# PE-side ordering of the control-logit matmuls on a PSUM bank shared with the gate rows

A Trainium2 kernel in raw Bass, reviewed for correctness before it was run.

## The reference

~~~python
import numpy as np
import jax
import jax.numpy as jnp
def _softmax(x, axis=-1):
    return jax.nn.softmax(x, axis=axis)
def _gelu(x):
    return jax.nn.gelu(x, approximate=True)
def _silu(x):
    return jax.nn.silu(x)
def _sigmoid(x):
    return jax.nn.sigmoid(x)
def _layernorm(x, axis=-1, eps=1e-5):
    m = jnp.mean(x, axis=axis, keepdims=True)
    v = jnp.var(x, axis=axis, keepdims=True)
    return (x - m) / jnp.sqrt(v + eps)
def _scatter_add(tgt, idx, src, axis=0):
    return tgt.at[idx].add(src)
def _segment_sum(src, seg, n):
    return jax.ops.segment_sum(src, seg, n)
kernel_name = 'mk_conv_preact_d1_conv_nchw512_abde29'
def setup_inputs(seed: int = 0):
    np.random.seed(seed)
    _w = jnp.asarray
    def _rec_inputs():
        import jax
        import jax.numpy as jnp
        _gk = jax.random.key(seed)
        x = -8.268e-05 + 0.9999 * jax.random.normal(jax.random.fold_in(_gk, 1), (32, 512, 56, 56), jnp.float32)
        return x
    x = _rec_inputs()
    def _L0_conv_setup():
        import jax, jax.numpy as jnp
        import numpy as np
        B, C, H, W = (32, 512, 56, 56)
        key = jax.random.key(seed)
        k1, k2, k3 = jax.random.split(key, 3)
        x = jax.random.normal(k1, (B, C, H, W), dtype=jnp.float32)
        scale = 1.0 / np.sqrt(C)
        W1 = jax.random.normal(k2, (C, C), dtype=jnp.float32) * scale
        W3 = jax.random.normal(k3, (C, C), dtype=jnp.float32) * scale
        return {'x': x, 'W1': W1, 'W3': W3}
    _L0_conv_all = _L0_conv_setup()
    _L0_conv_in = {k: v for k, v in _L0_conv_all.items() if k in ('W1', 'W3', )}
    del _L0_conv_all
    return {
        "x": x,
        "L0_conv_W1": _L0_conv_in["W1"],
        "L0_conv_W3": _L0_conv_in["W3"],
    }
def reference(x, L0_conv_W1, L0_conv_W3):
    import jax
    import jax.numpy as jnp
    def _L0_conv_ref(x, W1, W3):
        import jax, jax.numpy as jnp
        import numpy as np
        B, C, H, W = (32, 512, 56, 56)
        x = jax.nn.relu(x)
        avg_region = jnp.mean(x, axis=(2, 3), keepdims=True)
        peak_region = jnp.max(x, axis=(2, 3), keepdims=True)
        x = jnp.where(peak_region - avg_region < 0.5, 0.0, x)
        cmax = jnp.max(x, axis=1, keepdims=True)
        cmean = jnp.mean(x, axis=1, keepdims=True)
        bb = 1.0 - jnp.exp(-jnp.abs(cmax - cmean))
        x = bb * x
        x_max = jnp.max(x, axis=(2, 3), keepdims=True)
        pooled = jnp.mean(x, axis=(2, 3))
        control1 = jax.nn.sigmoid(pooled @ W1.T)[:, :, None, None]
        control3 = jax.nn.relu(pooled @ W3.T)
        control3 = jnp.where(control3 < 1.0, 1.2, control3)[:, :, None, None]
        thres = control1 * control3 * x_max
        return jnp.where(x < thres, 0.0, x)
    def _gn(v, G=32, eps=1e-5):
        B_, C_, H_, W_ = v.shape
        g = v.reshape(B_, G, C_ // G, H_, W_)
        m = jnp.mean(g, axis=(2, 3, 4), keepdims=True)
        s = jnp.var(g, axis=(2, 3, 4), keepdims=True)
        return ((g - m) / jnp.sqrt(s + eps)).reshape(v.shape)
    def _ln_c(v, eps=1e-6):
        m = jnp.mean(v, axis=1, keepdims=True)
        s = jnp.var(v, axis=1, keepdims=True)
        return (v - m) / jnp.sqrt(s + eps)
    def _ln_t(v, eps=1e-5):
        m = jnp.mean(v, axis=-1, keepdims=True)
        s = jnp.var(v, axis=-1, keepdims=True)
        return (v - m) / jnp.sqrt(s + eps)
    def _to_tokens(v):
        B_, C_, H_, W_ = v.shape
        return v.reshape(B_, C_, H_ * W_).transpose(0, 2, 1)
    def _from_tokens(t, like):
        B_, C_, H_, W_ = like.shape
        return t.transpose(0, 2, 1).reshape(B_, C_, H_, W_)
    x = x + _L0_conv_ref(_gn(x), L0_conv_W1, L0_conv_W3)
    return x
_drawn_inputs = setup_inputs
def setup_inputs(seed=0):
    import zlib
    import numpy as np
    out = dict(_drawn_inputs(seed))
    spreads = {}
    factors = {'L0_conv_W3': 7.162}
    for name, (base, spread) in spreads.items():
        noise = np.random.default_rng([zlib.crc32(name.encode()), seed]).standard_normal(out[name].shape)
        drawn = base * np.exp(spread * noise) if base else spread * noise
        out[name] = jnp.asarray(drawn.astype(out[name].dtype))
    for name, factor in factors.items():
        out[name] = (out[name] * factor).astype(out[name].dtype)
    return out
~~~

## The kernel before

This version failed with a data race:

~~~text
PsumBankConflict: PSUM bank conflict (core 0): PE WRITE(ps_gate) and the earlier DVE READ(ps_gate) both use PSUM bank 5, partitions 0-31, and nothing orders them: the earlier instruction is DVE instruction #2160 and engine PE is only synchronized with DVE instructions through #2153. Two engines may not access one 2048-byte PSUM bank within the same 32-partition quadrant at the same time, reads included and whether or not their bytes overlap (here partitions 0-127 on DVE and 0-127 on PE): the bank is one single-ported RAM per partition and the hardware does not arbitrate. On trn2 the NEFF runs to completion and NRT reports TRAINIUM_NC_ERROR_TYPE_PSUM_COLLISION (NRT_EXEC_COMPLETED_WITH_ERR, code 1004), a colliding read can return corrupted data and a colliding Activation or DVE write is mostly dropped; measured for every pairing of a PE write, an Activation read or write and a DVE read or write in one block, clean across quadrants and across banks. Order the two with a semaphore wait, or put them on different banks. (neuron-cc's scheduler fences such pairs, in a pass concourse does not run; Tile serializes the accesses to each PSUM bank.)
[cut]
~~~

~~~python
from contextlib import ExitStack
import concourse.bass as bass
from concourse import mybir
F32 = mybir.dt.float32
BF16 = mybir.dt.bfloat16
I32 = mybir.dt.int32
ALU = mybir.AluOpType
ACT = mybir.ActivationFunctionType
AX = mybir.AxisListType
P = 128
GROUPS = 32
GN_EPS = 1e-5
PEAK_MARGIN = 0.5
CONTROL_FLOOR = 1.0
CONTROL_DEFAULT = 1.2
SUBSET = 96
XCHUNK = 112
XR = 3
IN_PLACE = (0, 1)
KEPT_X = (2, 3)
LOAD_ORDER = (2, 0, 1, 3)
RELU_ORDER = (0, 1, 2, 3)
KEEP_ORDER = (0, 1, 2, 3)
class Steps:
    def __init__(self, eng, sem):
        self.eng, self.sem, self.done = eng, sem, 0
    def step(self, ins):
        self.done += 1
        ins.then_inc(self.sem, 1)
    def wait(self, back=0):
        if self.done > back:
            self.eng.wait_ge(self.sem, self.done - back)
def gated_sparsifier(nc, x, w1, w3, out):
    B, C, H, W = x.shape
    HW = H * W
    T = C // P
    HALF = HW // 2
    PER_GROUP = C // GROUPS
    NBLK = -(-HW // P)
    LAST_W = HW - P * (NBLK - 1)
    NT = -(-NBLK // 2)
    NX = HW // XCHUNK
    GROUP_T = (0, 3, 6, 9, NT)
    NG = len(GROUP_T) - 1
    GBLK = [min(2 * t, NBLK) for t in GROUP_T]
    GPIX = [min(P * b, HW) for b in GBLK]
    GMAX = max(GPIX[g + 1] - GPIX[g] for g in range(NG))
    SUMS = ((0, 2), (2, 3), (3, 4))
    NS = len(SUMS)
    assert T == 4 and NBLK == 25 and LAST_W == 64 and NX * XCHUNK == HW and NX % 4 == 0 and GMAX == 832
    x_tiles = x.rearrange("b (t p) h w -> b p t (h w)", p=P)
    out_tiles = out.rearrange("b (t p) h w -> b p t (h w)", p=P)
    with ExitStack() as ctx:
        def sb(name, shape, dt=F32):
            return ctx.enter_context(nc.sbuf_tensor(name, shape, dt))
        def ps(name, shape):
            return ctx.enter_context(nc.psum_tensor(name, shape, F32))
        def sem(name):
            return ctx.enter_context(nc.semaphore(name))
        xs = sb("xs", [P, XR, T, HW])
        rs = sb("rs", [P, 2, len(KEPT_X), HW])
        wt = sb("wt", [P, 2, T, C])
        junk = sb("junk", [P, HW], BF16)
        ident = sb("ident", [P, P])
        group_avg = sb("group_avg", [P, P])
        group_pick = sb("group_pick", [P, P])
        group_of = sb("group_of", [P, 8])
        row_group = sb("row_group", [P, 8])
        row_tile = sb("row_tile", [P, T])
        sel = sb("sel", [P, T, 32])
        chan_avg = sb("chan_avg", [P, 1])
        ones = sb("ones", [P, 1])
        zeros = sb("zeros", [P, P])
        half_neg = sb("half_neg", [P, T])
        squares = sb("squares", [P, T + 1])
        row_sum = sb("row_sum", [P, 1])
        row_mean = sb("row_mean", [P, T])
        gst = sb("gst", [P, 2, T])
        gsq = sb("gsq", [P, T])
        gvar = sb("gvar", [P, T])
        geps = sb("geps", [P, T])
        rstd = sb("rstd", [P, T])
        mrs = sb("mrs", [P, T])
        shift = sb("shift", [P, T])
        rsum = sb("rsum", [P, T])
        peak = sb("peak", [P, T])
        margin = sb("margin", [P, T])
        fails = sb("fails", [P, T])
        flag = sb("flag", [1, 1], I32)
        fpeak = sb("fpeak", [P, T])
        fmargin = sb("fmargin", [P, T])
        fkeep = sb("fkeep", [P, T])
        cmax = sb("cmax", [P, NBLK])
        means = sb("means", [P, NBLK])
        diff = sb("diff", [P, NBLK])
        absd = sb("absd", [P, NBLK])
        expd = sb("expd", [P, NBLK])
        bb = sb("bb", [P, NBLK])
        ymax_parts = sb("ymax_parts", [P, T, NG])
        ymax = sb("ymax", [P, T])
        pooled = sb("pooled", [P, T, NS])
        logits = sb("logits", [P, 2 * T])
        exp_neg = sb("exp_neg", [P, T])
        den = sb("den", [P, T])
        control1 = sb("control1", [P, T])
        c3_high = sb("c3_high", [P, T])
        c3_low = sb("c3_low", [P, T])
        control3 = sb("control3", [P, T])
        control = sb("control", [P, T])
        thres = sb("thres", [P, T])
        ps_turn = ps("ps_turn", [P, 2, 2, 512])
        ps_gate = ps("ps_gate", [P, 2, 1024])
        small0 = ps_gate[:, 0, GMAX:1024]
        small1 = ps_gate[:, 1, GMAX:1024]
        ps_means = small0[:, 0:NBLK]
        ps_logits = small0[:, 32:32 + 2 * T * NS].rearrange("p (o j) -> p o j", j=NS)
        ps_count = small0[0:1, 64:65]
        ps_group = small1[:, 0:2 * T].rearrange("p (a t) -> p a t", t=T)
        ps_rowsum = small1[:, 32:32 + XCHUNK]
        x_loaded = [[[sem(f"x_loaded_{p}_{t}_{h}") for h in range(2)] for t in range(T)] for p in range(XR)]
        x_stored = [[[sem(f"x_stored_{p}_{t}_{h}") for h in range(2)] for t in range(T)] for p in range(XR)]
        x_added = [[[sem(f"x_added_{p}_{t}_{h}") for h in range(2)] for t in range(len(IN_PLACE))]
                   for p in range(XR)]
        w_loaded = [sem("w1_loaded"), sem("w3_loaded")]
        pool_const = sem("pool_const")
        ident_ready = sem("ident_ready")
        const_step = sem("const_step")
        consts_ready = sem("consts_ready")
        w_turned = sem("w_turned")
        wt_ready = sem("wt_ready")
        act_step = sem("act_step")
        dve_step = sem("dve_step")
        pool_step = sem("pool_step")
        mask_step = sem("mask_step")
        sx_summed = sem("sx_summed")
        squared = sem("squared")
        row_mean_ready = sem("row_mean_ready")
        group_sums = sem("group_sums")
        group_copied = sem("group_copied")
        affine_ready = sem("affine_ready")
        relu_done = sem("relu_done")
        fails_ready = sem("fails_ready")
        count_ready = sem("count_ready")
        flag_ready = sem("flag_ready")
        r_final = sem("r_final")
        t_filled = sem("t_filled")
        t_read = sem("t_read")
        means_mm = sem("means_mm")
        means_ready = sem("means_ready")
        diffed = sem("diffed")
        bb_ready = sem("bb_ready")
        bb_rows = sem("bb_rows")
        gated = sem("gated")
        pooled_ready = sem("pooled_ready")
        logits_mm = sem("logits_mm")
        logits_ready = sem("logits_ready")
        exp_neg_ready = sem("exp_neg_ready")
        kept = sem("kept")
        added = sem("added")
        added_last = sem("added_last")
        def x_tile(s, t):
            return xs[:, s % XR, t, :]
        def r_tile(s, t):
            if t in IN_PLACE:
                return x_tile(s, t)
            return rs[:, s % 2, t - KEPT_X[0], :]
        def half(tile, h):
            return tile[:, HALF * h:HALF * (h + 1)]
        def dram_half(tiles, s, t, h):
            return tiles[s:s + 1, :, t, HALF * h:HALF * (h + 1)].rearrange("b p f -> (b p) f")
        def wait_loaded(eng, s, t):
            for h in range(2):
                eng.wait_ge(x_loaded[s % XR][t][h], 16 * (s // XR + 1))
        def gpix(tile, g, upto=None):
            return tile[:, GPIX[g]:GPIX[g + 1 if upto is None else upto]]
        block = ctx.enter_context(nc.Block())
        @block.sync
        def _(sp):
            def load(s, t, h, src=None):
                if s >= XR:
                    sp.wait_ge(x_stored[s % XR][t][h], 16 * (s // XR))
                sp.dma_start(half(x_tile(s, t), h), dram_half(x_tiles, s if src is None else src, t, h)
                             ).then_inc(x_loaded[s % XR][t][h], 16)
            def store(s, t, h):
                if s == B - 1:
                    sp.wait_ge(added_last, 2 * KEEP_ORDER.index(t) + h + 1)
                elif t in IN_PLACE:
                    sp.wait_ge(x_added[s % XR][t][h], 16 * (s // XR + 1))
                else:
                    sp.wait_ge(added, 4 * s + 2 * (t - KEPT_X[0]) + h + 1)
                sp.dma_start(dram_half(out_tiles, s, t, h), half(x_tile(s, t), h)
                             ).then_inc(x_stored[s % XR][t][h], 16)
            for t in LOAD_ORDER:
                for h in range(2):
                    load(0, t, h)
            for m, w in enumerate((w1, w3)):
                sp.dma_start(rs[:, 1, m, 0:T * C].rearrange("p (k c) -> p k c", k=T),
                             w.rearrange("(k p) c -> p k c", p=P)).then_inc(w_loaded[m], 16)
            for s in range(1, XR):
                for t in LOAD_ORDER:
                    for h in range(2):
                        load(s, t, h)
            for s in range(B - 1):
                nxt = s + XR
                def reload(t, h):
                    if nxt < B:
                        load(nxt, t, h)
                    elif nxt == B and t in IN_PLACE:
                        load(B, t, h, src=B - 1)
                store(s, 2, 0)
                store(s, 0, 0)
                store(s, 0, 1)
                store(s, 2, 1)
                store(s, 1, 0)
                store(s, 1, 1)
                reload(2, 0)
                store(s, 3, 0)
                reload(0, 0)
                reload(0, 1)
                reload(2, 1)
                store(s, 3, 1)
                reload(1, 0)
                reload(1, 1)
                reload(3, 0)
                reload(3, 1)
            for t in KEEP_ORDER:
                for h in range(2):
                    store(B - 1, t, h)
            for p in range(XR):
                for t in range(T):
                    for h in range(2):
                        sp.wait_ge(x_stored[p][t][h], 16 * ((B - 1 - p) // XR + 1))
        @block.tensor
        def _(pe):
            def turn(s, i):
                n = NT * s + i
                if n >= 2:
                    pe.wait_ge(t_read, n - 1)
                for b in range(2 * i, min(2 * i + 2, NBLK)):
                    w = min(P, HW - P * b)
                    for t in range(T):
                        mm = pe.transpose(ps_turn[0:w, n % 2, b - 2 * i, P * t:P * (t + 1)],
                                          r_tile(s, t)[:, P * b:P * b + w], ident[:, :])
                mm.then_inc(t_filled, 1)
            def channel_means(s, first, last):
                for b in range(first, last):
                    w = min(P, HW - P * b)
                    for t in range(T):
                        mm = pe.matmul(ps_means[0:w, b:b + 1], r_tile(s, t)[:, P * b:P * b + w], chan_avg[:, :],
                                       start=(t == 0), stop=(t == T - 1))
                if last == NBLK:
                    mm.then_inc(means_mm, 1)
            def spread(s, g):
                n = NG * s + g
                if n >= 2:
                    pe.wait_ge(gated, T * (n - 1))
                pe.wait_ge(bb_ready, n + 1)
                for b in range(GBLK[g], GBLK[g + 1]):
                    w = min(P, HW - P * b)
                    first = P * (b - GBLK[g])
                    mm = pe.matmul(ps_gate[:, g % 2, first:first + w], bb[0:w, b:b + 1].to_broadcast([w, P]),
                                   ident[0:w, 0:w], start=True, stop=True)
                mm.then_inc(bb_rows, 1)
            def sum_x(s):
                for n, t in enumerate(LOAD_ORDER):
                    wait_loaded(pe, s, t)
                    for c in range(NX):
                        k = c % 4
                        mm = pe.matmul(ps_rowsum[32 * k:32 * k + 32, :], sel[:, t, :],
                                       x_tile(s, t)[:, XCHUNK * c:XCHUNK * (c + 1)],
                                       start=(n == 0 and c < 4), stop=(n == T - 1 and c >= NX - 4),
                                       skip_group_check=True, tile_position=(0, 32 * k))
                mm.then_inc(sx_summed, 1)
            def group_stats(s):
                pe.wait_ge(row_mean_ready, s + 1)
                pe.matmul(ps_group[:, 0, :], group_pick[:, :], row_mean[:, :], start=True, stop=True)
                pe.wait_ge(squared, (T + 1) * (s + 1))
                first = LOAD_ORDER[0]
                pe.matmul(ps_group[:, 1, :], group_avg[:, :], squares[:, 0:T], start=True, stop=False,
                          skip_group_check=True)
                pe.matmul(ps_group[:, 1, first:first + 1], group_avg[:, :], squares[:, T:T + 1],
                          start=False, stop=True, skip_group_check=True).then_inc(group_sums, 1)
            def count_fails(s):
                pe.wait_ge(fails_ready, s + 1)
                for t in range(T):
                    mm = pe.matmul(ps_count, fails[:, t:t + 1], ones[:, :], start=(t == 0), stop=(t == T - 1))
                mm.then_inc(count_ready, 1)
            def control_logits(s):
                pe.matmul(ps_logits, zeros[:, :], zeros[:, 0:2 * T * NS].rearrange("p (o j) -> p o j", j=NS),
                          start=True, stop=False, skip_group_check=True)
                for k in range(T):
                    pe.wait_ge(pooled_ready, NS * T * s + T * (NS - 1) + k + 1)
                    for m in range(2):
                        for o in range(T):
                            mm = pe.matmul(ps_logits[:, T * m + o, :], wt[:, m, k, P * o:P * (o + 1)],
                                           pooled[:, k, :], start=False, stop=(k == T - 1),
                                           skip_group_check=True)
                mm.then_inc(logits_mm, 1)
            pe.wait_ge(consts_ready, 1)
            pe.wait_ge(ident_ready, 1)
            sum_x(0)
            group_stats(0)
            for m in range(2):
                pe.wait_ge(w_loaded[m], 16)
                for k in range(T):
                    n = T * m + k
                    if n >= 4:
                        pe.wait_ge(wt_ready, n - 3)
                    for c in range(T):
                        mm = pe.transpose(ps_turn[:, n // 2 % 2, n % 2, P * c:P * (c + 1)],
                                          rs[:, 1, m, C * c + P * k:C * c + P * (k + 1)], ident[:, :])
                    mm.then_inc(w_turned, 1)
            pe.wait_ge(wt_ready, 2 * T)
            count_fails(0)
            for s in range(B):
                pe.wait_ge(r_final, s + 1)
                turn(s, 0)
                turn(s, 1)
                if s > 0:
                    control_logits(s - 1)
                    pe.wait_ge(logits_ready, s)
                turn(s, 2)
                turn(s, 3)
                turn(s, 4)
                if s + 1 < B:
                    sum_x(s + 1)
                channel_means(s, 0, GBLK[2])
                if s + 1 < B:
                    group_stats(s + 1)
                channel_means(s, GBLK[2], NBLK)
                turn(s, 5)
                spread(s, 0)
                turn(s, 6)
                turn(s, 7)
                spread(s, 1)
                turn(s, 8)
                turn(s, 9)
                turn(s, 10)
                turn(s, 11)
                turn(s, 12)
                spread(s, 2)
                spread(s, 3)
                if s + 1 < B:
                    count_fails(s + 1)
            control_logits(B - 1)
        @block.scalar
        def _(act):
            steps = Steps(act, act_step)
            junk_step = Steps(act, squared)
            def square(s, t, cols, part):
                n = cols.stop - cols.start
                junk_step.wait()
                ins = act.activation(junk[:, 0:n], x_tile(s, t)[:, cols], ACT.Square, scale=float(HW) ** -0.5,
                                     accum_out=squares[:, part:part + 1])
                junk_step.step(ins)
            def square_first(s, h):
                t = LOAD_ORDER[0]
                act.wait_ge(x_loaded[s % XR][t][h], 16 * (s // XR + 1))
                square(s, t, slice(HALF * h, HALF * (h + 1)), t if h == 0 else T)
            def square_tile(s, n):
                t = LOAD_ORDER[n]
                wait_loaded(act, s, t)
                square(s, t, slice(0, HW), t)
            def row_means(s):
                act.wait_ge(sx_summed, s + 1)
                junk_step.wait()
                steps.step(act.activation(junk[:, 0:XCHUNK], ps_rowsum, ACT.Identity,
                                          scale=1.0 / (PER_GROUP * HW), accum_out=row_sum[:, :]))
                steps.wait()
                act.activation(row_mean[:, :], row_tile[:, :], ACT.Identity, scale=row_sum[:, :]
                               ).then_inc(row_mean_ready, 1)
            def copy_group(s):
                act.wait_ge(group_sums, s + 1)
                act.activation(gst[:, :, :], ps_group, ACT.Identity).then_inc(group_copied, 1)
            def relu(s, t):
                act.wait_ge(affine_ready, s + 1)
                if t in KEPT_X and s >= 2:
                    act.wait_ge(added, 4 * (s - 2) + 2 * (t - KEPT_X[0]) + 2)
                act.activation(r_tile(s, t), x_tile(s, t), ACT.Relu, bias=shift[:, t:t + 1],
                               scale=rstd[:, t:t + 1], accum_out=rsum[:, t:t + 1]).then_inc(relu_done, 1)
            def copy_means(s):
                act.wait_ge(means_mm, s + 1)
                act.activation(means[:, :], ps_means, ACT.Identity).then_inc(means_ready, 1)
            def gate_values(s, g):
                c = slice(GBLK[g], GBLK[g + 1])
                act.wait_ge(diffed, NG * s + g + 1)
                steps.step(act.activation(absd[:, c], diff[:, c], ACT.Abs))
                steps.wait()
                steps.step(act.activation(expd[:, c], absd[:, c], ACT.Exp, scale=-1.0))
                steps.wait()
                act.activation(bb[:, c], expd[:, c], ACT.Identity, scale=-1.0, bias=ones[:, :]
                               ).then_inc(bb_ready, 1)
            def pool_sum(s, j, t):
                a, b = SUMS[j]
                act.wait_ge(gated, NG * T * s + T * (b - 1) + t + 1)
                y = gpix(r_tile(s, t), a, b)
                act.activation(y, y, ACT.Identity, accum_out=pooled[:, t, j:j + 1]).then_inc(pooled_ready, 1)
            def control_exp(s):
                act.wait_ge(logits_ready, s + 1)
                act.activation(exp_neg[:, :], logits[:, 0:T], ACT.Exp, scale=-1.0).then_inc(exp_neg_ready, 1)
            act.wait_ge(consts_ready, 1)
            square_first(0, 0)
            square_first(0, 1)
            for n in range(1, T):
                square_tile(0, n)
            row_means(0)
            copy_group(0)
            act.wait_ge(wt_ready, 2 * T)
            for t in RELU_ORDER:
                relu(0, t)
            for s in range(B):
                has_next = s + 1 < B
                if has_next:
                    square_first(s + 1, 0)
                if s > 0:
                    control_exp(s - 1)
                if has_next:
                    square_first(s + 1, 1)
                    for n in range(1, T):
                        square_tile(s + 1, n)
                    row_means(s + 1)
                    copy_group(s + 1)
                copy_means(s)
                gate_values(s, 0)
                if has_next:
                    relu(s + 1, RELU_ORDER[0])
                gate_values(s, 1)
                if has_next:
                    relu(s + 1, RELU_ORDER[1])
                    relu(s + 1, RELU_ORDER[2])
                gate_values(s, 2)
                if has_next:
                    relu(s + 1, RELU_ORDER[3])
                for t in range(2):
                    pool_sum(s, 0, t)
                gate_values(s, 3)
                for t in range(2, T):
                    pool_sum(s, 0, t)
                for j in range(1, NS):
                    for t in range(T):
                        pool_sum(s, j, t)
            control_exp(B - 1)
        @block.vector
        def _(dve):
            MASK_STEPS = 4
            steps = Steps(dve, dve_step)
            consts = Steps(dve, const_step)
            dve.memset(chan_avg[:, :], 1.0 / C)
            dve.memset(ones[:, :], 1.0)
            dve.memset(zeros[:, :], 0.0)
            dve.memset(cmax[:, :], 0.0)
            dve.memset(ps_means, 0.0)
            dve.memset(half_neg[:, :], -0.5)
            dve.memset(sel[:, :, :], 0.0)
            dve.wait_ge(ident_ready, 1)
            dve.tensor_reduce(row_tile[:, :], ident[:, :].rearrange("p (k t g) -> p t k g", k=4, t=T), AX.XY,
                              ALU.add)
            dve.tensor_reduce(row_group[:, :], ident[:, :].rearrange("p (a g) -> p g a", g=8), AX.X, ALU.add)
            consts.step(dve.tensor_reduce(group_of[:, :], ident[:, :].rearrange("p (g c) -> p g c", g=8), AX.X,
                                          ALU.add))
            consts.wait()
            for t in range(T):
                dve.tensor_copy(sel[:, t, 8 * t:8 * (t + 1)], group_of[:, :])
            for g in range(8):
                dve.tensor_copy(group_pick[:, PER_GROUP * g:PER_GROUP * (g + 1)],
                                row_group[:, g:g + 1].to_broadcast([P, PER_GROUP]))
                ins = dve.tensor_scalar(group_avg[:, PER_GROUP * g:PER_GROUP * (g + 1)],
                                        group_of[:, g:g + 1].to_broadcast([P, PER_GROUP]), 1.0 / PER_GROUP, None,
                                        ALU.mult)
            ins.then_inc(consts_ready, 1)
            for n in range(2 * T):
                dve.wait_ge(w_turned, n + 1)
                dve.tensor_scalar(wt[:, n // T, n % T, :], ps_turn[:, n // 2 % 2, n % 2, :], 1.0 / HW, None,
                                  ALU.mult).then_inc(wt_ready, 1)
            def peaks(s):
                dve.wait_ge(relu_done, T * (s + 1))
                a, b = IN_PLACE[0], KEPT_X[0]
                dve.tensor_reduce(peak[:, a:b], xs[:, s % XR, a:b, 0:SUBSET], AX.X, ALU.max)
                steps.step(dve.tensor_reduce(peak[:, b:T], rs[:, s % 2, :, 0:SUBSET], AX.X, ALU.max))
            def margins(s):
                steps.wait()
                steps.step(dve.scalar_tensor_tensor(margin[:, :], rsum[:, :], -1.0 / HW, peak[:, :],
                                                    ALU.mult, ALU.add))
            def find_fails(s):
                steps.wait()
                dve.tensor_scalar(fails[:, :], margin[:, :], PEAK_MARGIN, None, ALU.is_lt
                                  ).then_inc(fails_ready, 1)
            def read_count(s):
                dve.wait_ge(count_ready, s + 1)
                dve.tensor_copy(flag[:, :], ps_count).then_inc(flag_ready, 1)
            def mask_channels(s):
                masks = Steps(dve, mask_step)
                masks.done = MASK_STEPS * s
                for t in range(T):
                    ins = dve.tensor_reduce(fpeak[:, t:t + 1], r_tile(s, t), AX.X, ALU.max)
                masks.step(ins)
                masks.wait()
                masks.step(dve.scalar_tensor_tensor(fmargin[:, :], rsum[:, :], -1.0 / HW, fpeak[:, :],
                                                    ALU.mult, ALU.add))
                masks.wait()
                masks.step(dve.tensor_scalar(fkeep[:, :], fmargin[:, :], PEAK_MARGIN, None, ALU.is_ge))
                masks.wait()
                for t in range(T):
                    ins = dve.tensor_scalar(r_tile(s, t), r_tile(s, t), fkeep[:, t:t + 1], None, ALU.mult)
                masks.step(ins)
                masks.wait()
                dve.sem_inc(r_final, 1)
                assert masks.done == MASK_STEPS * (s + 1)
            def settle_channels(s):
                dve.wait_ge(flag_ready, s + 1)
                open_channels = dve.value_load(flag[0:1, 0:1], min_val=0, max_val=C)
                with dve.If(open_channels > 0):
                    mask_channels(s)
                with dve.Else():
                    dve.sem_inc(mask_step, MASK_STEPS)
                    dve.sem_inc(r_final, 1)
            def block_max(s, i):
                n = NT * s + i
                dve.wait_ge(t_filled, n + 1)
                if i < NT - 1:
                    ins = dve.tensor_reduce(cmax[:, 2 * i:2 * i + 2], ps_turn[:, n % 2, :, :], AX.X, ALU.max)
                else:
                    ins = dve.tensor_reduce(cmax[0:LAST_W, 2 * i:2 * i + 1], ps_turn[0:LAST_W, n % 2, 0, :], AX.X,
                                            ALU.max)
                ins.then_inc(t_read, 1)
            def differ(s, g):
                c = slice(GBLK[g], GBLK[g + 1])
                dve.wait_ge(t_read, NT * s + GROUP_T[g + 1])
                dve.wait_ge(means_ready, s + 1)
                dve.tensor_tensor(diff[:, c], cmax[:, c], means[:, c], ALU.subtract).then_inc(diffed, 1)
            def gate(s, g, t):
                if t == 0:
                    dve.wait_ge(bb_rows, NG * s + g + 1)
                y = gpix(r_tile(s, t), g)
                n = GPIX[g + 1] - GPIX[g]
                dve.tensor_tensor_reduce(out=y, in0=y, in1=ps_gate[:, g % 2, 0:n], scale=1.0, scalar=0.0,
                                         op0=ALU.mult, op1=ALU.max, accum_out=ymax_parts[:, t, g:g + 1]
                                         ).then_inc(gated, 1)
            def top(s):
                dve.wait_ge(gated, NG * T * (s + 1))
                steps.step(dve.tensor_reduce(ymax[:, :], ymax_parts[:, :, :], AX.X, ALU.max))
            def control_sums(s):
                dve.wait_ge(logits_mm, s + 1)
                dve.tensor_reduce(logits[:, :], ps_logits, AX.X, ALU.add).then_inc(logits_ready, 1)
                dve.wait_ge(logits_ready, s + 1)
                dve.scalar_tensor_tensor(c3_high[:, :], logits[:, T:2 * T], CONTROL_FLOOR,
                                         logits[:, T:2 * T], ALU.is_ge, ALU.mult)
                steps.step(dve.tensor_scalar(c3_low[:, :], logits[:, T:2 * T], CONTROL_FLOOR, CONTROL_DEFAULT,
                                             ALU.is_lt, ALU.mult))
            def threshold(s):
                steps.wait()
                steps.step(dve.tensor_tensor(control3[:, :], c3_high[:, :], c3_low[:, :], ALU.add))
                dve.wait_ge(exp_neg_ready, s + 1)
                steps.step(dve.tensor_scalar(den[:, :], exp_neg[:, :], 1.0, None, ALU.add))
                steps.wait(back=1)
                steps.step(dve.tensor_tensor(control[:, :], control3[:, :], ymax[:, :], ALU.mult))
                steps.wait(back=1)
                steps.step(dve.reciprocal(control1[:, :], den[:, :]))
                steps.wait()
                steps.step(dve.tensor_tensor(thres[:, :], control[:, :], control1[:, :], ALU.mult))
            def keep_tile(s, t):
                r = r_tile(s, t)
                dve.scalar_tensor_tensor(r, r, thres[:, t:t + 1], r, ALU.is_ge, ALU.mult).then_inc(kept, 1)
            peaks(0)
            margins(0)
            find_fails(0)
            read_count(0)
            settle_channels(0)
            for s in range(B):
                block_max(s, 0)
                block_max(s, 1)
                if s > 0:
                    control_sums(s - 1)
                block_max(s, 2)
                if s > 0:
                    threshold(s - 1)
                if s > 0:
                    steps.wait()
                    for t in KEEP_ORDER:
                        keep_tile(s - 1, t)
                block_max(s, 3)
                block_max(s, 4)
                differ(s, 0)
                block_max(s, 5)
                differ(s, 1)
                for i in range(3):
                    block_max(s, 6 + i)
                    gate(s, 0, i)
                gate(s, 0, 3)
                differ(s, 2)
                for i in range(4):
                    block_max(s, 9 + i)
                    gate(s, 1, i)
                differ(s, 3)
                nxt = s + 1
                gate(s, 2, 0)
                gate(s, 2, 1)
                gate(s, 2, 2)
                if nxt < B:
                    peaks(nxt)
                gate(s, 2, 3)
                if nxt < B:
                    margins(nxt)
                    find_fails(nxt)
                gate(s, 3, 0)
                if nxt < B:
                    read_count(nxt)
                gate(s, 3, 1)
                if nxt < B:
                    settle_channels(nxt)
                gate(s, 3, 2)
                gate(s, 3, 3)
                top(s)
            last = B - 1
            control_sums(last)
            threshold(last)
            steps.wait()
            for n, t in enumerate(KEEP_ORDER):
                keep_tile(last, t)
                if t in IN_PLACE:
                    wait_loaded(dve, B, t)
                    other = x_tile(B, t)
                else:
                    other = r_tile(last, t)
                dve.wait_ge(kept, T * last + n + 1)
                for h in range(2):
                    o = half(x_tile(last, t), h)
                    dve.tensor_tensor(o, o, half(other, h), ALU.add).then_inc(added_last, 1)
        @block.gpsimd
        def _(pool):
            steps = Steps(pool, pool_step)
            pool.memset(ident[:, :], 0.0).then_inc(pool_const, 1)
            pool.wait_ge(pool_const, 1)
            pool.affine_select(out=ident[:, :], in_=ident[:, :], compare_op=ALU.not_equal, fill=1.0, base=0,
                               pattern=[[-1, P]], channel_multiplier=1).then_inc(ident_ready, 1)
            pool.wait_ge(consts_ready, 1)
            def affine(s):
                pool.wait_ge(group_copied, s + 1)
                steps.step(pool.tensor_tensor(gsq[:, :], gst[:, 0, :], gst[:, 0, :], ALU.mult))
                steps.wait()
                steps.step(pool.tensor_tensor(gvar[:, :], gst[:, 1, :], gsq[:, :], ALU.subtract))
                steps.wait()
                steps.step(pool.tensor_scalar(geps[:, :], gvar[:, :], 0.0, GN_EPS, ALU.max, ALU.add))
                steps.wait()
                steps.step(pool.tensor_tensor(rstd[:, :], geps[:, :], half_neg[:, :], ALU.pow))
                steps.wait()
                steps.step(pool.tensor_tensor(mrs[:, :], gst[:, 0, :], rstd[:, :], ALU.mult))
                steps.wait()
                pool.tensor_scalar(shift[:, :], mrs[:, :], -1.0, 1.0, ALU.mult, ALU.mult).then_inc(affine_ready, 1)
            affine(0)
            for s in range(B):
                if s > 0:
                    for t in IN_PLACE:
                        pool.wait_ge(kept, T * (s - 1) + KEEP_ORDER.index(t) + 1)
                        for h in range(2):
                            pool.dma_start(half(x_tile(s - 1, t), h), dram_half(x_tiles, s - 1, t, h),
                                           accum_op=ALU.add).then_inc(x_added[(s - 1) % XR][t][h], 16)
                    pool.wait_ge(kept, T * s)
                if s + 1 < B:
                    affine(s + 1)
                if s > 0:
                    for t in KEPT_X:
                        for h in range(2):
                            o = half(x_tile(s - 1, t), h)
                            pool.tensor_tensor(o, o, half(r_tile(s - 1, t), h), ALU.add).then_inc(added, 1)
_INS = ["x", "L0_conv_W1", "L0_conv_W3"]
def kernel(**inputs):
    import numpy as np
    import concourse.bacc as bacc
    from concourse.bass_utils import run_bass_kernel_spmd
    nc = bacc.Bacc("TRN2", target_bir_lowering=False, num_devices=1, dynamic_dma_scratch_size=1024)
    arrays, args = {}, []
    for name in _INS:
        a = np.ascontiguousarray(inputs[name])
        arrays[f"in_{name}"] = a
        args.append(nc.dram_tensor(f"in_{name}", a.shape, mybir.dt.from_np(a.dtype), kind="ExternalInput").ap())
    shape = inputs["x"].shape
    args.append(nc.dram_tensor("out_0", shape, F32, kind="ExternalOutput").ap())
    gated_sparsifier(nc, *args)
    r = run_bass_kernel_spmd(nc, [arrays], core_ids=[0])
    return r.results[0]["out_0"]
~~~

## The change

The gate buffer `ps_gate` also holds small results (channel means, control logits, fail count) in the columns past 832, so those results share PSUM banks with the gate rows. The change makes PE wait on `pooled_ready` before the zeroing matmul that opens the logit accumulation. Once the first pooled sum of the last pixel group exists, the vector engine has finished reading the gate rows in that bank. The aim is to remove the reported bank conflict without moving any data.

~~~diff
--- before.py
+++ after.py
@@ -285,8 +285,9 @@
                 for t in range(T):
                     mm = pe.matmul(ps_count, fails[:, t:t + 1], ones[:, :], start=(t == 0), stop=(t == T - 1))
                 mm.then_inc(count_ready, 1)
             def control_logits(s):
+                pe.wait_ge(pooled_ready, NS * T * s + T * (NS - 1) + 1)
                 pe.matmul(ps_logits, zeros[:, :], zeros[:, 0:2 * T * NS].rearrange("p (o j) -> p o j", j=NS),
                           start=True, stop=False, skip_group_check=True)
                 for k in range(T):
                     pe.wait_ge(pooled_ready, NS * T * s + T * (NS - 1) + k + 1)
~~~

## The check

The check is the build for the chip, then a run in the instruction-level simulator with its race detector on. The run must end, and the outputs must be finite and agree with the reference within bounds. The ways it can end:

A. it passes
B. a data race: two accesses to the same memory (SBUF, PSUM or DRAM) that nothing orders, a PSUM bank conflict among them
C. a semaphore race: a wait that different increments can meet, or an increment or clear that is not ordered with a wait and can change what the wait sees
D. deadlock or hang: instructions wait on each other for ever, whether the build finds the cycle, the simulator stops, or the run times out
E. NaN or inf turns up in an output or on the way
F. wrong values: finite, but they differ from the reference by more than the check allows
G. a read of memory that was never written or still holds another tile's data, or an access out of bounds
H. the build refuses the kernel: no space, an operand or instruction that the hardware rules do not allow, or a check of the builder such as low-precision accumulation
I. the chip stops the program with an error

## The review, before the run

**Where the old race was.** `ps_turn` takes banks 0–3 and `ps_gate` takes banks 4–7. `small0` is columns 832–1023 of `ps_gate[:, 0]`, so it lies in bank 5. Bank 5 also holds columns 512–767 of the gate rows for groups 0 and 2.

The DVE instruction numbers locate the failure. Count engine instructions only, with two per `tensor_tensor_reduce` that writes an accumulator. Setup and first checks are 43 and a full trip is 67. Trip 0 lacks 12 and trip 31 lacks 5, giving 2170 at `top(31)`. Ten back from there, #2160 is `gate(31, 2, 3)`, and #2153 is `differ(31, 3)`.

PE knew #2153 through `diffed` and `bb_ready` in `spread(31, 3)`. The racing write is therefore the zeroing matmul in the trailing `control_logits(B - 1)`. Earlier trips were covered by `count_fails(s + 1)`, whose `fails_ready` wait follows `gate(s, 2, 3)` in DVE order. The last trip has no such call.

**The new wait.** `pooled_ready` rises 12 per sample, in order j = 0, 1, 2 and t = 0..3. The value `NS * T * s + T * (NS - 1) + 1` is 12s + 9, which is `pool_sum(s, 2, 0)`. That ACT instruction waits for `gated >= 16s + 13`, the completion of `gate(s, 3, 0)`. All of `gate(s, 2, *)` comes earlier on DVE, so PE is ordered behind #2160. DVE may still be in `gate(s, 3, 1..3)`, but those read banks 6 and 7.

**Deadlock.** The k = 0 wait below it already required the same value, so no new dependency is added. ACT's pooled sums do not depend on anything PE issues after this point. Safe.

**Other users of bank 5.**
- `control_sums` reads the logits after `logits_mm`. Inside the loop PE then waits for `logits_ready` before `channel_means`.
- `copy_means` precedes `gate_values` on ACT, and `spread(s, 0)` waits for `bb_ready`.
- `read_count` is covered by `flag_ready` and then `r_final`.
- `spread(s, 2)` waits until `gate(s, 0)` has finished.

**Bank 7.** `sum_x(s + 1)` follows `turn(s, 4)`, whose `t_read` wait puts it after `gate(s - 1, 3, 3)`. The ACT reads complete before `spread(s, 1)` through `bb_ready`. Safe.

**Accumulation bits.** Per the Trainium skill's PSUM page, a starting matmul clears the bits of its bank in the quadrants it writes. The zero matmul sets all 24 logit columns, and no starting write to bank 5 falls before the last k. `sum_x` starts once per quadrant. The extra square column accumulates on a freshly written column. Safe.

**Tail not reached by the earlier run.**
- `logits_mm` reaches 31 + 1 = 32, as `control_sums(31)` needs.
- `keep_tile(31, t)` follows all pooled sums through PE's k = 3 wait.
- `wait_loaded(dve, 32, t)` wants 176 on slot 2. That slot gets ten loads (samples 2 to 29) plus `load(B, t, h, src=B - 1)`.
- That extra load waits for ten stores, 160. It lands in slot 2, while sample 31 is in slot 1.
- `kept` reaches 4·31 + n + 1, and `added_last` reaches 8, matching the last stores.
- Final `x_stored` waits are 11, 11 and 10 stores for slots 0, 1 and 2. Correct.

**Numerics.** `group_pick` and `row_tile` select the right group sums. E[x²] − mean² is taken over near-zero means. `wt` carries 1/HW. The three `SUMS` slices cover all four pixel groups. Sigmoid, the 1.2 default and the `is_ge` mask match the reference. `ps_means` and `cmax` are preset for the 64-pixel last block, so nothing unwritten is read. The subset peak test is conservative, with an exact fallback.

**Least trusted place.** The hard cut at `thres` deserves least trust. The order of fp32 sums can flip a few elements that lie exactly at the threshold. The run had never reached the output comparison, so this is the only part without prior evidence.

A 0.89, B 0.04, C 0.01, D 0.01, E 0.01, F 0.03, G 0.005, H 0.003, I 0.002.

Forecast: A.

## The result

The version passed the check. It also gave the right result on a Trainium2 chip.

## Why

The change moves the first write of the logit accumulation behind a wait. The earlier run decides what that write collided with.

**The racing pair.** `ps_turn` fills banks 0–3, so `ps_gate[:, 0]` is banks 4 and 5. `small0` starts at column 832 of it, inside bank 5. Gate rows of groups 0 and 2 take columns 0–767, so their last 256 columns share bank 5 with `ps_logits`.

Counting DVE instructions, with two for each `tensor_tensor_reduce` with `accum_out` and none for the mask branch, gives 43 before the loop. The 32 trips then add 67 each, less 12 in the first and 5 in the last. `top(31)` is #2170, `differ(31, 3)` is #2153 and `gate(31, 2, 3)` is #2160–2161. Both numbers in the message fit.

PE knew #2153 through `pe.wait_ge(bb_ready, n + 1)` in `spread(31, 3)`. Its next write to bank 5 was the zeroing matmul of the trailing `control_logits(B - 1)`. The `pooled_ready` wait in the `k` loop already had the needed value, but it stood one matmul too late.

**What orders it now.** The new line waits for 12s + 9, which is `pool_sum(s, 2, 0)`. That ACT instruction waits for `gated` ≥ 16s + 13, the completion of `gate(s, 3, 0)`. All four `gate(s, 2, t)` come before it on DVE. The gates that may still run, `gate(s, 3, 1..3)`, read banks 6 and 7. The run with the added wait is clean.

**How narrow the value is.** By the code, 12s + 8 would also do, because `pool_sum(s, 1, 3)` needs `gated` ≥ 16s + 12. Of group 2, a value of 12s + 5 would cover only `gate(s, 2, 0)`, and in the trailing call it would leave three reads of bank 5 unordered. A value of 12s + 13 would hang PE already in `control_logits(0)`: it needs `pool_sum(1, 0, 0)`, which waits for gates whose rows PE spreads later in that same trip. For s = 31 the value lies past the last increment. None of these was run.

**No new cycle.** The `k = 0` wait asks for the same value, and only the zeroing matmul stands between the two waits. No increment that ACT or DVE needs comes from that matmul, so PE is blocked no longer than before.

**Why earlier trips were clean.** `count_fails(s + 1)` ends each trip but the last, and it first waits for `fails_ready` ≥ s + 2. `find_fails(nxt)` follows `gate(s, 2, 3)` on DVE, so PE already knew that read. The last trip skips `count_fails`, which left the zeroing matmul bare.

**Other users of bank 5.**
- `control_sums` reads the logits before `pe.wait_ge(logits_ready, s)` lets PE go on to `channel_means`.
- `copy_means(s)` precedes `gate_values(s, 0)` on ACT, and `spread(s, 0)` waits for `bb_ready`.
- `read_count` finishes before `r_final` rises, and PE waits for `r_final` before its next write there.

**Accumulation.** The zeroing matmul has `start=True` and covers all 24 logit columns. The later ones have `start=False`, and PE issues nothing else to bank 5 between them. Another `start=True` there would have cleared the bits and lost partial sums.

**The tail after the old stop.** `logits_mm` reaches 32. Slot 2 gets ten loads and one extra, matching the 176 in `wait_loaded(dve, B, t)`. `added_last` reaches 8. The run ended with correct outputs.

**Not settled.** Nothing printed states whether `mask_channels` ever ran. The count fits with none of its instructions, which suggests that it did not run in the earlier run, so the passes may say nothing about that branch. How close any element lay to `thres` is not shown either.

## On a chip

A simulator pass leaves open accuracy differences on the chip. For this kernel the question is closed as far as the reported chip run goes, since it gave the right result.

## The review in hindsight

The review was right, and the deciding step was its count of DVE instructions. It placed #2160 at `gate(31, 2, 3)` and #2153 at `differ(31, 3)`, which named the trailing zeroing matmul as the racing write. It then followed `pooled_ready` 12s + 9 through `gated` ≥ 16s + 13 to show that every group 2 gate is finished. It also explained why the other trips did not race: `count_fails(s + 1)` is missing only at the end.

One real flaw is small. The review calls the output comparison "the only part without prior evidence", yet it has its own section titled "Tail not reached by the earlier run". The final `control_sums`, `threshold`, `keep_tile` and `added_last` chain had no prior evidence either, and neither did the extra loads' use. The review checked those counts by hand, so the forecast did not suffer. It also passed over whether the inputs ever reach `mask_channels`, whose code a passing run may leave untested.

## What to carry to other kernels

When small results share a PSUM bank with a large buffer, check the first write of each accumulation, including a zeroing matmul, against every other engine's reads and writes of the whole bank. A wait that stands after that write does not protect it, even if its value is right. Check the tail call on its own, because the call that ordered the two in every other trip may be skipped there. Instruction numbers in a race report can be counted out to find the exact trip.
